# A change to a kernel

A Trainium2 kernel in raw Bass. Each change is traced through the code before it is run; then its result is given, and at the end why.

## The inputs

From the reference program:

~~~python
kernel_name = 'mk_adj_preln_d2_adj_r2_103d2d'
_drawn_inputs = setup_inputs
def setup_inputs(seed: int=0):
    np.random.seed(seed)
    _w = jnp.asarray
    def _rec_inputs():
        import jax
        import jax.numpy as jnp
        _gk = jax.random.key(seed)
        x = -0.000929 + 1 * jax.random.normal(jax.random.fold_in(_gk, 1), (4096, 128), jnp.float32)
        _w = (1.0 + jnp.arange(4096, dtype=jnp.float32)) ** (-0.5)
        _w = _w / _w.mean()
        _pij = jnp.clip(0.000976562 * _w[:, None] * _w[None, :], 0.0, 1.0)
        _a = jax.random.uniform(jax.random.fold_in(_gk, 2), (4096, 4096)) < _pij
        _a = jnp.logical_or(_a, jnp.eye(4096, dtype=bool))
        _af = _a.astype(jnp.float32)
        adj = _af
        return (x, adj)
    x, adj = _rec_inputs()
    def _L0_gnn_setup():
        import jax, jax.numpy as jnp
        import numpy as np
        N = 4096
        D = 128
        EDGE_P = 0.005
        key = jax.random.key(seed)
        kx, ka, kb = jax.random.split(key, 3)
        x = jax.random.normal(kx, (N, D), dtype=jnp.float32)
        adj = (jax.random.uniform(ka, (N, N)) < EDGE_P).astype(jnp.float32)
        adj = jnp.maximum(adj, jnp.eye(N, dtype=jnp.float32))
        beta = jax.random.uniform(kb, (1,), dtype=jnp.float32)
        return {'x': x, 'adj': adj, 'beta': beta}
    _L0_gnn_all = _L0_gnn_setup()
    _L0_gnn_in = {k: v for k, v in _L0_gnn_all.items() if k in ('beta',)}
    del _L0_gnn_all
    def _L1_gnn_setup():
        import jax, jax.numpy as jnp
        import numpy as np
        key = jax.random.key(seed)
        k1, k2, k3, k4 = jax.random.split(key, 4)
        n, in_dim, out_dim = (8192, 128, 128)
        h = jax.random.normal(k1, (n, in_dim), dtype=jnp.float32)
        adj = jax.random.uniform(k2, (n, n), dtype=jnp.float32)
        W_self = jax.random.normal(k3, (in_dim, out_dim), dtype=jnp.float32) * (1.0 / np.sqrt(in_dim))
        W_neigh = jax.random.normal(k4, (in_dim, out_dim), dtype=jnp.float32) * (1.0 / np.sqrt(in_dim))
        return {'h': h, 'adj': adj, 'W_self': W_self, 'W_neigh': W_neigh}
    _L1_gnn_all = _L1_gnn_setup()
    _L1_gnn_in = {k: v for k, v in _L1_gnn_all.items() if k in ('W_self', 'W_neigh')}
    del _L1_gnn_all
    return {'x': x, 'adj': adj, 'L0_gnn_beta': _L0_gnn_in['beta'], 'L1_gnn_W_self': _L1_gnn_in['W_self'], 'L1_gnn_W_neigh': _L1_gnn_in['W_neigh']}
def setup_inputs(seed=0):
    import zlib
    import numpy as np
    out = dict(_drawn_inputs(seed))
    spreads = {}
    factors = {}
    for name, (base, spread) in spreads.items():
        noise = np.random.default_rng([zlib.crc32(name.encode()), seed]).standard_normal(out[name].shape)
        drawn = base * np.exp(spread * noise) if base else spread * noise
        out[name] = jnp.asarray(drawn.astype(out[name].dtype))
    for name, factor in factors.items():
        out[name] = (out[name] * factor).astype(out[name].dtype)
    return out
~~~

## The kernel

This version passes the check below. Lines that stand in the diff are not repeated here, as marked.

~~~python
import concourse.bass as bass
from concourse import mybir
from contextlib import ExitStack
def gnn_program(nc, x_in, adj_in, beta_in, w_self_in, w_neigh_in, out):
    fp32, fp16, bf16, fp8 = mybir.dt.float32, mybir.dt.float16, mybir.dt.bfloat16, mybir.dt.float8e4
    u8 = mybir.dt.uint8
    ALU, ACT = mybir.AluOpType, mybir.ActivationFunctionType
    N, D = x_in.shape
    P = 128
    T = N // P
    ROWS = 512
    TPS = ROWS // P
    NS = N // ROWS
    PAIRS = T // 2
# ... lines 15 to 20 stand in the diff
    LN2 = 0.6931471805599453
    MASK = 2.0 ** 30
    EPS = 1e-5
    FP8_ONE, FP8_MINUS_ONE = 0x38, 0xB8
    TW = 2 * D + 1
    x_v = x_in.rearrange("(t p) d -> p t d", p=P)
    out_v = out.rearrange("(t p) d -> p t d", p=P)
    adj_v = adj_in.rearrange("(t p) j -> p t j", p=P)
    ctx = ExitStack()
    with ctx:
        def sb(name, shape, dt):
            return ctx.enter_context(nc.sbuf_tensor(name, shape, dt))
        def sem(name):
            return ctx.enter_context(nc.semaphore(name))
        adj_tb = sb("adj_t", [P, NS * T * ROWS], u8)
        x_sb = sb("x_sb", [P, T * D], fp32)
        table = sb("table", [P, T * TW], fp16)
        unit_t = sb("unit_t", [P, 2 * N], fp16)
        stage = sb("stage", [P, 2 * TPS * PW], fp32)
        adjm1b = sb("adjm1", [P, 2 * TPS * 2 * P], u8)
        e_hi = sb("e_hi", [P, 2 * 2 * ROWS], fp16)
        e_lo = sb("e_lo", [P, 2 * 2 * ROWS], fp16)
        acc_sb = sb("acc_sb", [P, TPS * TW], fp32)
        small = sb("small", [P, 48], fp32)
        scales2 = sb("scales2", [P, 2 * T], fp32)
        mask_id = sb("mask_id", [P, P], bf16)
        mean_h = sb("mean_h", [P, D], fp32)
        zeros_w = sb("zeros_w", [P, P], fp16)
        ps = ctx.enter_context(nc.psum_tensor("ps", [P, 8, 512], fp32))
        adj_t = adj_tb[:, :].bitcast(fp8)
        adjm1 = adjm1b[:, :].bitcast(fp8)
        room = [0]
        def early(count, dt):
            size = count * (2 if dt == fp16 else 4)
            ap = adj_t[:, room[0]:room[0] + size].bitcast(dt)
            room[0] += size
            return ap
        h_f = early(T * D, fp32)
        u_f = early(T * D, fp32)
        stats = early(T * 6, fp32)
        mv = early(T * 2, fp32)
        ident = early(P, fp32)
        ones_w = early(P, fp16)
        var_e, rstd, scale_h, bias_h, norm2, norm2_g, rnorm = [early(T, fp32) for _ in range(7)]
        neg_half = small[:, 32:40]
# ... lines 66 to 76 stand in the diff
        exp_bias = small[:, 3:4]
        b_sq = small[:, 4:5]
        b_zero = small[:, 5:6]
        b_inv = small[:, 6:7]
        b_keep = small[:, 7:8]
        b_pos = small[:, 8:9]
        no_edge = small[:, 12:16]
        den_s = small[:, 16:20]
        rden = small[:, 20:24]
        stats2 = small[:, 24:30]
# ... lines 87 to 92 stand in the diff
        acc_v = acc_sb[:, :].rearrange("p (t w) -> p t w", w=TW)
        XP = 4
        TX = T // XP
        s_x = [sem(f"x_loaded{i}") for i in range(XP)]
        s_beta = sem("beta_loaded")
        s_w = sem("weights_loaded")
        s_stage = [sem(f"stage_loaded{i}") for i in range(2)]
        s_out = sem("out_stored")
        s_ident = sem("ident_ready")
        s_first = sem("constants_ready")
        s_maskid = sem("mask_identity_ready")
        s_step = sem("dve_step")
        s_var = sem("variance_ready")
        s_rstd = sem("rstd_ready")
        s_scales = sem("scales_ready")
        s_h = sem("h_ready")
        s_norm2 = sem("norm2_ready")
        s_rnorm = sem("rnorm_ready")
        s_unit = sem("unit_ready")
        s_tp = sem("transposed")
# ... lines 113 to 119 stand in the diff
        s_ehi = sem("exp_hi_ready")
        s_exp = sem("exp_ready")
        s_elo = sem("exp_lo_ready")
        s_adjt = sem("adj_t_ready")
        s_pvhi = sem("pv_high_done")
        s_pvlo = sem("pv_low_done")
        s_evac = sem("acc_evacuated")
        s_den = sem("denominator_step")
        s_rows = sem("rows_step")
        s_pool_waited = sem("pool_waited")
        s_dve_waited = sem("dve_waited")
        s_var2 = sem("variance2_ready")
        s_pool2 = sem("pool_step2")
        s_rs2 = sem("scales2_ready")
        s_h2 = sem("h2_ready")
        s_hh2 = sem("table2_high_ready")
        s_tab2 = sem("table2_ready")
        s_ident2 = sem("ident2_ready")
# ... lines 138 to 143 stand in the diff
        s_res = sem("result_ready")
        RS = 8
        CREDIT = 2
        ONE = 1
# ... lines 148 to 158 stand in the diff
                        sp.wait_ge(s_adjm1, s * PAIRS + q * 4 + (2 * i - 4 + 2 + CREDIT_ADJ))
                        sp.dma_start(stage[:, i * TPS * PW:(i + 1) * TPS * PW].rearrange("p (t c) -> p t c", c=PW),
# ... lines 161 to 168 stand in the diff
                             x_sb[:, g * ROWS:(g + 1) * ROWS].rearrange("p (t d) -> p t d", d=D)).then_inc(s_out, 16)
            sp.wait_ge(s_out, 16 * NS)
        @block.gpsimd
        def _(pool):
            pool.memset(c_scale, HS).then_inc(s_first, 1)
            pool.memset(c_minus, -1.0).then_inc(s_first, 1)
            pool.memset(neg_half, -0.5).then_inc(s_first, 1)
            pool.memset(ident, 0.0).then_inc(s_ident, 1)
            pool.memset(ones_w, 1.0).then_inc(s_first, 1)
            pool.memset(zeros_w[:, :], 0.0).then_inc(s_first, 1)
            pool.memset(tab_v[:, :, 2 * D:TW], 1.0).then_inc(s_first, 1)
            pool.wait_ge(s_ident, 1)
            pool.affine_select(out=ident, in_=ident, compare_op=ALU.not_equal, fill=1.0, base=0,
                               pattern=[[-1, P]], channel_multiplier=1).then_inc(s_ident, 1)
            pool.wait_ge(s_first, 3)
            hv = h_f.rearrange("p (t d) -> p t d", d=D)
            def low_parts(g):
                a, b = g * TPS, (g + 1) * TPS
# ... lines 187 to 203 stand in the diff
                dst = adjm1b[:, half * TPS * 2 * P:(half + 1) * TPS * 2 * P].rearrange("p (t c) -> p t c", c=2 * P)
                pool.tensor_scalar(dst, src[:, :, half * 2 * P:(half + 1) * 2 * P], -FP8_MINUS_ONE, FP8_MINUS_ONE,
                                   ALU.mult, ALU.add).then_inc(s_adjm1, 1)
            def scales_of_x2(s):
                var, mean = var2[:, s * TPS:(s + 1) * TPS], mean2[:, s * TPS:(s + 1) * TPS]
                at = s * 3
                pool.wait_ge(s_var2, (s + 1) * TPS)
                pool.tensor_tensor(var, var, neg_half[:, 0:TPS], ALU.pow).then_inc(s_pool2, 1)
                pool.wait_ge(s_pool2, at + 1)
                pool.tensor_tensor(var, var, c_scale, ALU.mult).then_inc(s_pool2, 1)
                pool.wait_ge(s_pool2, at + 2)
                pool.tensor_tensor(mean, mean, var, ALU.mult).then_inc(s_pool2, 1)
                pool.wait_ge(s_pool2, at + 3)
                pool.tensor_tensor(mean, mean, c_minus, ALU.mult).then_inc(s_rs2, 1)
            for s in range(NS):
                with pool.Fori(0, PAIRS // UNROLL) as k:
                    for u in range(UNROLL):
                        if u % 2 == 0:
                            pool.wait_ge(s_stage[u // 2], (k + (s * (PIECES // 2) + 1)) * 16)
                        pool.wait_ge(s_scores, k * UNROLL + (s * PAIRS + u - 1 + CREDIT))
                        pool.sem_inc(s_pool_waited, 1)
                        convert(u)
                if s >= 2:
                    scales_of_x2(s - 2)
            scales_of_x2(NS - 2)
            pool.wait_ge(s_adjm1, NS * PAIRS + CREDIT_ADJ)
            pool.memset(ident2, 0.0).then_inc(s_ident2, 1)
            pool.wait_ge(s_ident2, 1)
            pool.affine_select(out=ident2, in_=ident2, compare_op=ALU.not_equal, fill=1.0, base=0,
                               pattern=[[-1, P]], channel_multiplier=1).then_inc(s_ident2, 1)
            scales_of_x2(NS - 1)
        @block.scalar
        def _(act):
            act.preload_act_table(ACT.Exp)
            def unit_high(g):
                act.wait_ge(s_tp, g + 1)
                act.activation(unit_t[:, g * ROWS:(g + 1) * ROWS], ps[:, 4 + g % 4, :], ACT.Copy).then_inc(s_uhi, 1)
            for i in range(XP):
                act.wait_ge(s_scales, i + 1)
# ... lines 243 to 258 stand in the diff
                        n = s * PAIRS + k * UNROLL + u
                        bank = 4 + 2 * (u % 2)
                        hi = e_hi[:, (u % 2) * 2 * ROWS:(u % 2 + 1) * 2 * ROWS]
                        sc = ps[:, bank:bank + 2, :].rearrange("p a b -> p (a b)")
                        act.wait_ge(s_scores, n + 1 + CREDIT)
                        act.wait_ge(s_pvhi, n - 1 + CREDIT)
                        act.wait_ge(s_adjt, n - 1 + CREDIT)
                        act.activation(hi, sc, ACT.Exp, bias=exp_bias, scale=exp_scale).then_inc(s_ehi, 1)
                        act.activation(sc, sc, ACT.Exp, bias=exp_bias, scale=exp_scale).then_inc(s_exp, 1)
            for t in range(T):
                if t % TPS == 0:
                    act.wait_ge(s_rs2, t // TPS + 1)
# ... lines 271 to 282 stand in the diff
            def then(ins):
                steps[0] += 1
                ins.then_inc(s_step, 1)
                dve.wait_ge(s_step, steps[0])
            mv_v = mv.rearrange("p (t c) -> p t c", c=2)
            def variances(i):
                dve.wait_ge(s_x[i], 16)
                for t in range(i * TX, (i + 1) * TX):
                    last = dve.bn_stats(stats[:, t * 6:(t + 1) * 6], x_sb[:, t * D:(t + 1) * D])
                then(last)
                for t in range(i * TX, (i + 1) * TX):
                    last = dve.bn_aggr(mv[:, t * 2:(t + 1) * 2], stats[:, t * 6:(t + 1) * 6])
                then(last)
                dve.tensor_scalar(var_e[:, i * TX:(i + 1) * TX], mv_v[:, i * TX:(i + 1) * TX, 1], EPS, None,
                                  ALU.add).then_inc(s_var, 1)
            def scales(i):
                part = slice(i * TX, (i + 1) * TX)
                dve.wait_ge(s_rstd, i + 1)
                then(dve.tensor_scalar(scale_h[:, part], rstd[:, part], HS, None, ALU.mult))
                dve.scalar_tensor_tensor(bias_h[:, part], mv_v[:, part, 0], -1.0, scale_h[:, part],
                                         ALU.mult, ALU.mult).then_inc(s_scales, 1)
            def norms(i):
                part = slice(i * TX, (i + 1) * TX)
                for t in range(i * TX, (i + 1) * TX):
                    dve.wait_ge(s_h, t + 1)
                    last = dve.tensor_tensor_reduce(
                        out=u_f[:, t * D:(t + 1) * D], in0=h_f[:, t * D:(t + 1) * D], in1=h_f[:, t * D:(t + 1) * D],
# ... lines 310 to 320 stand in the diff
                                  unit_t[:, g * ROWS:(g + 1) * ROWS], ALU.subtract).then_inc(s_ulo, 1)
            dve.sem_inc(s_adjm1, CREDIT_ADJ)
            dve.sem_inc(s_pvhi, CREDIT)
            dve.sem_inc(s_pvlo, CREDIT)
            dve.sem_inc(s_adjt, CREDIT)
# ... lines 326 to 335 stand in the diff
            then(dve.tensor_scalar(b_keep, b_sq, 1e-36, None, ALU.is_gt))
            then(dve.scalar_tensor_tensor(beta_s, beta, b_keep, b_zero, ALU.mult, ALU.add))
            then(dve.reciprocal(b_inv, beta_s))
            then(dve.tensor_scalar(exp_scale, beta_s, 1.0 / (HS * HS), None, ALU.mult))
            then(dve.tensor_scalar(b_pos, beta, 0.0, None, ALU.max))
# ... lines 341 to 370 stand in the diff
                ne, den, r = no_edge[:, 0:1], den_s[:, 0:1], rden[:, 0:1]
                if step == 0:
                    dve.wait_ge(s_evac, done + ONE)
                    dve.tensor_scalar(ne, acc(2 * D, 1), 0.0, None, ALU.is_equal).then_inc(s_rows, 1)
                    after(1)
                    dve.scalar_tensor_tensor(den, acc(2 * D, 1), HS, ne, ALU.mult, ALU.add).then_inc(s_rows, 1)
                    after(2)
                    dve.reciprocal(r, den).then_inc(s_rows, 1)
                if step == 1:
                    after(3)
                    dve.scalar_tensor_tensor(x_row, acc(0, D), r, x_row, ALU.mult, ALU.add).then_inc(s_rows, 1)
                if step == 2:
                    after(4)
                    dve.scalar_tensor_tensor(x_row, acc(D, D), r, x_row, ALU.mult, ALU.add).then_inc(s_rows, 1)
                    after(5)
                    dve.scalar_tensor_tensor(x_row, mean_h[:, :], ne, x_row, ALU.mult, ALU.add).then_inc(s_rows, 1)
                if step == 3:
                    after(6)
                    dve.bn_stats(stats2, x_row).then_inc(s_rows, 1)
                    after(7)
                    dve.sem_inc(s_dve_waited, 1)
                    dve.bn_aggr(mv2, stats2).then_inc(s_rows, 1)
                    after(8)
                    dve.tensor_copy(mean_dst, mv2[:, 0:1])
                    dve.tensor_scalar(var_dst, mv2[:, 1:2], EPS, None, ALU.add).then_inc(s_var2, 1)
            with dve.Fori(0, NS) as s:
                with dve.Fori(0, PAIRS // UNROLL) as k:
                    for u in range(UNROLL):
                        n = s * PAIRS + k * UNROLL + u
                        bank = 4 + 2 * (u % 2)
                        sl = slice((u % 2) * 2 * ROWS, (u % 2 + 1) * 2 * ROWS)
                        dve.wait_ge(s_ehi, n + 1)
                        dve.tensor_scalar(adj_tb[:, bass.ds(s * T * ROWS + k * UNROLL * 2 * ROWS + u * 2 * ROWS, 2 * ROWS)],
                                          e_hi[:, sl], 0.0, FP8_ONE, ALU.is_gt, ALU.mult).then_inc(s_adjt, 1)
                        dve.wait_ge(s_exp, n + 1)
                        dve.wait_ge(s_pvlo, n - 1 + CREDIT)
                        dve.tensor_tensor(e_lo[:, sl], ps[:, bank:bank + 2, :].rearrange("p a b -> p (a b)"),
                                          e_hi[:, sl], ALU.subtract).then_inc(s_elo, 1)
                        with dve.If(s > 0):
                            prev = nc.s_assert_within(s - 1, 0, NS - 2,
                                skip_runtime_bounds_check_because="the branch is taken from the second supertile on")
                            finish_rows(u, s, x_sb[:, bass.ds(prev * ROWS + k * D, D)],
                                        lambda at, size: acc_sb[:, bass.ds(k * TW + at, size)],
# ... lines 414 to 419 stand in the diff
                a, b = g * TPS, (g + 1) * TPS
                dve.wait_ge(s_h2, (g + 1) * TPS)
                dve.tensor_copy(tab_v[:, a:b, D:2 * D], h2_v[:, a:b, :]).then_inc(s_hh2, 1)
# ... lines 423 to 442 stand in the diff
                                             ALU.mult)
                then(last)
# ... lines 445 to 453 stand in the diff
            for g in range(NS):
                pe.wait_ge(s_unit, (g + 1) * TPS)
                if g >= 4:
                    pe.wait_ge(s_ulo, g - 3)
                for t in range(TPS):
                    at = (g * TPS + t) * D
                    last = pe.transpose(ps[:, 4 + g % 4, t * P:(t + 1) * P], u_f[:, at:at + D], ident)
                last.then_inc(s_tp, 1)
            pe.wait_ge(s_ulo, NS)
            pe.wait_ge(s_maskid, 1)
            def scores(s, pair, par, n):
                pe.wait_ge(s_elo, n - 1 + CREDIT)
                pe.wait_ge(s_adjm1, n + 1 + CREDIT_ADJ)
                for c in range(2):
                    dst = ps[:, 4 + 2 * par + c, :]
                    ch = pair * (2 * P) + c * P
                    hi_j, lo_j = unit_t[:, bass.ds(ch, P)], unit_t[:, bass.ds(N + ch, P)]
                    hi_i, lo_i = unit_t[:, bass.ds(s * ROWS, ROWS)], unit_t[:, bass.ds(N + s * ROWS, ROWS)]
                    pe.matmul(dst, lo_j, hi_i, start=True, stop=False)
                    pe.matmul(dst, hi_j, lo_i, start=False, stop=False)
                    pe.matmul(dst, hi_j, hi_i, start=False, stop=False)
                    for t in range(TPS):
                        at = (par * TPS + t) * 2 * P + c * P
                        last = pe.matmul(dst[:, t * P:(t + 1) * P], adjm1[:, at:at + P], mask_id[:, :],
                                         start=False, stop=(t == TPS - 1))
                last.then_inc(s_scores, 1)
            def attend(part, pair, par, n, end=False):
                high = part is e_hi
                lo = 0 if high else D
                if high:
                    pe.wait_ge(s_ehi, n + 1)
                else:
                    pe.wait_ge(s_elo, n + 1 + CREDIT)
                for c in range(2):
                    mov = table[:, bass.ds((pair * 2 + c) * TW + lo, TW - lo)]
                    for t in range(TPS):
                        at = par * 2 * ROWS + c * ROWS + t * P
                        last = pe.matmul(ps[:, t, lo:TW], part[:, at:at + P], mov, start=False, stop=end and c == 1)
# ... lines 492 to 501 stand in the diff
                        n = s * PAIRS + k * UNROLL + u
                        if not (end and u == UNROLL - 1):
                            scores(s, k * UNROLL + (u + 1), (u + 1) % 2, n + 1)
                        else:
                            with pe.If(s < NS - 1):
                                scores(nc.s_assert_within(s + 1, 1, NS - 1, skip_runtime_bounds_check_because=
                                    "the branch is not taken in the last supertile"), 0, 0, n + 1)
                        if first and u == 0:
                            pe.wait_ge(s_evac, s + ONE)
                            for t in range(TPS):
                                pe.matmul(ps[:, t, 0:TW], zeros_w[:, :], tab(0), start=True, stop=False)
                        attend(e_hi, k * UNROLL + u, u % 2, n)
# ... lines 514 to 537 stand in the diff
                if g >= 2:
                    pe.wait_ge(s_res, g - 1)
                for b in range(T):
                    if g == 0 and b % TPS == 0:
                        pe.wait_ge(s_tab2, b // TPS + 1)
                    for t in range(TPS):
                        at = (g * T + b) * ROWS + t * P
                        last = pe.matmul(ps[:, 4 * (g % 2) + t, 0:TW], adj_t[:, at:at + P], tab(b),
                                         start=(b == 0), stop=(b == T - 1))
# ... lines 547 to 559 stand in the diff
    import concourse.bacc as _bacc
    from concourse import mybir as _mybir
    from concourse.bass_utils import run_bass_kernel_spmd as _run
    nc = _bacc.Bacc("TRN2", target_bir_lowering=False, num_devices=1)
    arrays, args = {}, []
    for name in _INS:
        a = _np.ascontiguousarray(inputs[name])
        arrays[f"in_{name}_dram"] = a
        args.append(nc.dram_tensor(f"in_{name}_dram", a.shape, _mybir.dt.from_np(a.dtype), kind="ExternalInput").ap())
    shape = inputs["x"].shape
    args.append(nc.dram_tensor("out_0_dram", shape, _mybir.dt.float32, kind="ExternalOutput").ap())
    gnn_program(nc, *args)
    r = _run(nc, [arrays], core_ids=[0])
    return r.results[0]["out_0_dram"]
~~~

## The check

Each version is built for the chip and then run in the instruction-level simulator with its race detector on. The run must end, and the outputs must be finite and agree with the reference within bounds. A version can fail by a data race, a semaphore race, a deadlock, NaN or inf, wrong values, a read of memory that it has not written, or a refusal by the build. The simulator fills memory that was never written with NaN and refuses most reads of bytes that still belong to an earlier tile.

## Change 1, to the kernel above

~~~diff
--- before.py
+++ after.py
@@ -15,6 +15,7 @@
     PIECES = PAIRS // 2
     PW = 4 * P
     UNROLL = 4
+    WS = 1024.0
     HS = 256.0
     CREDIT_ADJ = 3
     E_BITS = 14
@@ -66,11 +67,18 @@
         c_scale = small[:, 40:44]
         c_minus = small[:, 44:48]
         h2_f = unit_t[:, :].bitcast(fp32)
-        w_cat = stage[:, 0:2 * D]
-        ident2 = stage[:, 256:384]
-        neigh = stage[:, 512:1024]
-        neigh_t = stage[:, 1024:1536]
-        h2_t = stage[:, 1536:2048]
+        room2 = [0]
+        def late(count, dt):
+            size = count * (2 if dt == fp16 else 4) // 4
+            ap = stage[:, room2[0]:room2[0] + size]
+            room2[0] += size
+            return ap if dt == fp32 else ap.bitcast(dt)
+        w_in = late(2 * D, fp32)
+        w_hi, w_lo = late(2 * D, fp16), late(2 * D, fp16)
+        ident2 = late(P, fp16)
+        neigh = late(ROWS, fp32)
+        neigh_p = late(2 * ROWS, fp16)
+        parts_t = late(4 * ROWS, fp16)
         beta = small[:, 0:1]
         beta_s = small[:, 1:2]
         exp_scale = small[:, 2:3]
@@ -87,6 +95,8 @@
         mv2 = small[:, 30:32]
         mean2 = scales2[:, 0:T]
         var2 = scales2[:, T:2 * T]
+        def post_bank(g):
+            return 4 * (g % 2) if g < NS - 1 else 4 * ((g + 1) % 2)
         def tab(t, lo=0, hi=TW):
             return table[:, t * TW + lo:t * TW + hi]
         tab_v = table[:, :].rearrange("p (t w) -> p t w", w=TW)
@@ -113,7 +123,8 @@
         s_uhi = sem("unit_hi_ready")
         s_ulo = sem("unit_lo_ready")
         s_hh = sem("table_high_ready")
-        s_tab = sem("table_ready")
+        s_tab = sem("table_low_by_gpsimd")
+        s_tab_v = sem("table_low_by_vector")
         s_cs = sem("colsum_ready")
         s_adjm1 = sem("adjm1_ready")
         s_scores = sem("scores_ready")
@@ -138,6 +149,7 @@
         s_agg = sem("agg_ready")
         s_aggden = sem("agg_step")
         s_neigh = sem("neigh_ready")
+        s_wsplit = sem("weights_split")
         s_post_t = sem("post_transposed")
         s_post_c = sem("post_copied")
         s_post_m = sem("post_multiplied")
@@ -148,11 +160,10 @@
         block = ctx.enter_context(nc.Block())
         @block.sync
         def _(sp):
+            sp.dma_start(beta, beta_in.partition_broadcast(P)).then_inc(s_beta, 16)
             for i in range(XP):
                 sp.dma_start(x_sb[:, i * TX * D:(i + 1) * TX * D].rearrange("p (t d) -> p t d", d=D),
                              x_v[:, TX * i:TX * (i + 1), :]).then_inc(s_x[i], 16)
-                if i == 0:
-                    sp.dma_start(beta, beta_in.partition_broadcast(P)).then_inc(s_beta, 16)
             with sp.Fori(0, NS) as s:
                 with sp.Fori(0, PIECES // 2) as q:
                     for i in range(2):
@@ -161,8 +172,8 @@
                                      adj_v[:, bass.ds(s * TPS, TPS), bass.ds(q * 2 * PW + i * PW, PW)]
                                      ).then_inc(s_stage[i], 16)
             sp.wait_ge(s_adjm1, NS * PAIRS + CREDIT_ADJ)
-            sp.dma_start(w_cat[:, 0:D], w_neigh_in).then_inc(s_w, 16)
-            sp.dma_start(w_cat[:, D:2 * D], w_self_in).then_inc(s_w, 16)
+            sp.dma_start(w_in[:, 0:D], w_neigh_in).then_inc(s_w, 16)
+            sp.dma_start(w_in[:, D:2 * D], w_self_in).then_inc(s_w, 16)
             for g in range(NS):
                 sp.wait_ge(s_res, g + 1)
                 sp.dma_start(out_v[:, g * TPS:(g + 1) * TPS, :],
@@ -187,17 +198,26 @@
                 pool.wait_ge(s_hh, g + 1)
                 pool.tensor_tensor(tab_v[:, a:b, 0:D], hv[:, a:b, :], tab_v[:, a:b, D:2 * D], ALU.subtract
                                    ).then_inc(s_tab, 1)
-            for i in range(XP + 1):
+            def units(i):
+                for t in range(i * TX, (i + 1) * TX):
+                    pool.tensor_scalar(u_f[:, t * D:(t + 1) * D], h_f[:, t * D:(t + 1) * D], rnorm[:, t:t + 1], HS,
+                                       ALU.mult, ALU.mult).then_inc(s_unit, 1)
+            def inverse_roots(i):
                 if i < XP:
                     part = slice(i * TX, (i + 1) * TX)
                     pool.wait_ge(s_var, i + 1)
                     pool.tensor_tensor(rstd[:, part], var_e[:, part], neg_half, ALU.pow).then_inc(s_rstd, 1)
-                if i >= 1:
-                    part = slice((i - 1) * TX, i * TX)
-                    pool.wait_ge(s_norm2, i)
+                if i >= 2:
+                    part = slice((i - 2) * TX, (i - 1) * TX)
+                    pool.wait_ge(s_norm2, i - 1)
                     pool.tensor_tensor(rnorm[:, part], norm2_g[:, part], neg_half, ALU.pow).then_inc(s_rnorm, 1)
-            for g in range(NS):
-                low_parts(g)
+                    pool.wait_ge(s_rnorm, i - 1)
+                    units(i - 2)
+            for i in range(XP + 2):
+                inverse_roots(i)
+                if i >= 3:
+                    low_parts(2 * i - 6)
+                    low_parts(2 * i - 5)
             def convert(u):
                 slot, half = u // 2, u % 2
                 src = stage[:, slot * TPS * PW:(slot + 1) * TPS * PW].rearrange("p (t c) -> p t c", c=PW)
@@ -243,16 +263,11 @@
                 for t in range(i * TX, (i + 1) * TX):
                     act.activation(h_f[:, t * D:(t + 1) * D], x_sb[:, t * D:(t + 1) * D], ACT.Relu,
                                    bias=bias_h[:, t:t + 1], scale=scale_h[:, t:t + 1]).then_inc(s_h, 1)
-                    if t % TPS == TPS - 1:
-                        a, b = t - TPS + 1, t + 1
-                        act.wait_ge(s_h, t + 1)
-                        act.activation(tab_v[:, a:b, D:2 * D], h_f.rearrange("p (t d) -> p t d", d=D)[:, a:b, :],
-                                       ACT.Copy).then_inc(s_hh, 1)
-                if i >= 1:
-                    unit_high(2 * i - 2)
-                    unit_high(2 * i - 1)
-            unit_high(NS - 2)
-            unit_high(NS - 1)
+                if i == 3:
+                    unit_high(0)
+                    unit_high(1)
+            for g in range(2, NS):
+                unit_high(g)
             with act.Fori(0, NS) as s:
                 with act.Fori(0, PAIRS // UNROLL) as k:
                     for u in range(UNROLL):
@@ -271,12 +286,13 @@
                 act.activation(h2_f[:, t * D:(t + 1) * D], x_sb[:, t * D:(t + 1) * D], ACT.Relu,
                                bias=mean2[:, t:t + 1], scale=var2[:, t:t + 1]).then_inc(s_h2, 1)
             for g in range(NS):
-                b0 = 4 * (g % 2)
-                act.wait_ge(s_post_t, g + 1)
+                b0 = post_bank(g)
                 if g >= 1:
                     act.wait_ge(s_post_m, g)
-                act.activation(neigh_t, ps[:, b0, :], ACT.Copy).then_inc(s_post_c, 1)
-                act.activation(h2_t, ps[:, b0 + 1, :], ACT.Copy, scale=1.0 / HS).then_inc(s_post_c, 1)
+                for i in range(2):
+                    act.wait_ge(s_post_t, 2 * g + i + 1)
+                    act.activation(parts_t[:, i * 2 * ROWS:(i + 1) * 2 * ROWS], ps[:, b0 + i, :].bitcast(fp16), ACT.Copy
+                                   ).then_inc(s_post_c, 1)
         @block.vector
         def _(dve):
             steps = [0]
@@ -310,11 +326,9 @@
                         scale=1.0, scalar=0.0, op0=ALU.mult, op1=ALU.add, accum_out=norm2[:, t:t + 1])
                 then(last)
                 dve.tensor_scalar(norm2_g[:, part], norm2[:, part], 1e-20, None, ALU.max).then_inc(s_norm2, 1)
-            def units(i):
-                dve.wait_ge(s_rnorm, i + 1)
-                for t in range(i * TX, (i + 1) * TX):
-                    dve.tensor_scalar(u_f[:, t * D:(t + 1) * D], h_f[:, t * D:(t + 1) * D], rnorm[:, t:t + 1], HS,
-                                      ALU.mult, ALU.mult).then_inc(s_unit, 1)
+            def table_high(g):
+                dve.tensor_copy(tab_v[:, g * TPS:(g + 1) * TPS, D:2 * D],
+                                h_f.rearrange("p (t d) -> p t d", d=D)[:, g * TPS:(g + 1) * TPS, :]).then_inc(s_hh, 1)
             def unit_low(g):
                 dve.wait_ge(s_uhi, g + 1)
                 dve.tensor_tensor(unit_t[:, N + g * ROWS:N + (g + 1) * ROWS], ps[:, 4 + g % 4, :],
@@ -326,10 +340,6 @@
             dve.sem_inc(s_elo, CREDIT)
             dve.sem_inc(s_scores, CREDIT)
             dve.sem_inc(s_rows, TPS * RS)
-            variances(0)
-            scales(0)
-            variances(1)
-            scales(1)
             dve.wait_ge(s_beta, 16)
             then(dve.tensor_tensor(b_sq, beta, beta, ALU.mult))
             then(dve.tensor_scalar(b_zero, b_sq, 1e-36, 1e-18, ALU.is_le, ALU.mult))
@@ -341,30 +351,38 @@
             then(dve.tensor_scalar(exp_bias, b_pos, -1.0, E_BITS * LN2, ALU.mult, ALU.add))
             dve.wait_ge(s_ident, 2)
             dve.tensor_scalar(mask_id[:, :], ident, b_inv, MASK * HS * HS, ALU.mult, ALU.mult).then_inc(s_maskid, 1)
+            variances(0)
+            variances(1)
+            scales(0)
+            variances(2)
+            scales(1)
             norms(0)
-            variances(2)
+            table_high(0)
+            table_high(1)
+            variances(3)
             scales(2)
-            units(0)
             norms(1)
-            variances(3)
+            table_high(2)
+            table_high(3)
             scales(3)
-            units(1)
+            norms(2)
+            table_high(4)
+            table_high(5)
             unit_low(0)
             unit_low(1)
-            norms(2)
-            unit_low(2)
-            unit_low(3)
-            units(2)
             norms(3)
-            unit_low(4)
-            unit_low(5)
-            units(3)
-            unit_low(6)
-            unit_low(7)
-            dve.wait_ge(s_cs, 1)
-            then(dve.tensor_scalar(mean_h[:, :], ps[:, 0, 0:D], 1.0 / (HS * N), None, ALU.mult))
-            dve.scalar_tensor_tensor(mean_h[:, :], ps[:, 0, D:2 * D], 1.0 / (HS * N), mean_h[:, :],
-                                     ALU.mult, ALU.add).then_inc(s_evac, ONE)
+            table_high(6)
+            table_high(7)
+            for g in range(2, NS - 2):
+                unit_low(g)
+            for g in range(NS - 2, NS):
+                dve.wait_ge(s_hh, g + 1)
+                dve.tensor_tensor(tab_v[:, g * TPS:(g + 1) * TPS, 0:D],
+                                  h_f.rearrange("p (t d) -> p t d", d=D)[:, g * TPS:(g + 1) * TPS, :],
+                                  tab_v[:, g * TPS:(g + 1) * TPS, D:2 * D], ALU.subtract).then_inc(s_tab_v, 1)
+            unit_low(NS - 2)
+            unit_low(NS - 1)
+            dve.sem_inc(s_evac, ONE)
             def finish_rows(step, done, x_row, acc, at, mean_dst, var_dst):
                 def after(i):
                     dve.wait_ge(s_rows, at + i)
@@ -414,6 +432,10 @@
                                         (s * TPS + k) * RS, mean2[:, bass.ds(prev * TPS + k, 1)],
                                         var2[:, bass.ds(prev * TPS + k, 1)])
                 dve.wait_ge(s_pvlo, s * PAIRS + (PAIRS + CREDIT))
+                dve.sem_inc(s_dve_waited, 1)
+                with dve.If(s < 1):
+                    dve.wait_ge(s_cs, 1)
+                    dve.tensor_scalar(mean_h[:, :], ps[:, 0, 3 * D:4 * D], 1.0 / (HS * N), None, ALU.mult)
                 dve.tensor_copy(acc_v, ps[:, 0:TPS, 0:TW]).then_inc(s_evac, 1)
             h2_v = h2_f.rearrange("p (t d) -> p t d", d=D)
             def second_table(g):
@@ -423,20 +445,47 @@
                 dve.wait_ge(s_hh2, g + 1)
                 dve.tensor_tensor(tab_v[:, a:b, 0:D], h2_v[:, a:b, :], tab_v[:, a:b, D:2 * D], ALU.subtract
                                   ).then_inc(s_tab2, 1)
+            last_rows = [x_sb[:, (T - TPS + t) * D:(T - TPS + t + 1) * D] for t in range(TPS)]
             second_table(0)
+            dve.wait_ge(s_evac, NS + ONE)
+            then(dve.tensor_scalar(no_edge, acc_v[:, :, 2 * D], 0.0, None, ALU.is_equal))
+            then(dve.scalar_tensor_tensor(den_s, acc_v[:, :, 2 * D], HS, no_edge, ALU.mult, ALU.add))
+            then(dve.reciprocal(rden, den_s))
             for t in range(TPS):
-                for u in range(UNROLL):
-                    tn = T - TPS + t
-                    finish_rows(u, NS, x_sb[:, tn * D:(tn + 1) * D],
-                                lambda at, size: acc_sb[:, t * TW + at:t * TW + at + size],
-                                (NS * TPS + t) * RS, mean2[:, tn:tn + 1], var2[:, tn:tn + 1])
-            for g in range(1, NS):
+                last = dve.scalar_tensor_tensor(last_rows[t], acc_v[:, t, 0:D], rden[:, t:t + 1], last_rows[t],
+                                                ALU.mult, ALU.add)
+            then(last)
+            second_table(1)
+            for t in range(TPS):
+                last = dve.scalar_tensor_tensor(last_rows[t], acc_v[:, t, D:2 * D], rden[:, t:t + 1], last_rows[t],
+                                                ALU.mult, ALU.add)
+            then(last)
+            second_table(2)
+            for t in range(TPS):
+                last = dve.scalar_tensor_tensor(last_rows[t], mean_h[:, :], no_edge[:, t:t + 1], last_rows[t],
+                                                ALU.mult, ALU.add)
+            then(last)
+            last_st = acc_sb[:, 0:TPS * 6]
+            last_mv = acc_sb[:, TPS * 6:TPS * 8].rearrange("p (t c) -> p t c", c=2)
+            for t in range(TPS):
+                last = dve.bn_stats(last_st[:, t * 6:(t + 1) * 6], last_rows[t])
+            then(last)
+            for t in range(TPS):
+                last = dve.bn_aggr(last_mv[:, t, :], last_st[:, t * 6:(t + 1) * 6])
+            then(last)
+            then(dve.tensor_copy(mean2[:, T - TPS:T], last_mv[:, :, 0]))
+            dve.tensor_scalar(var2[:, T - TPS:T], last_mv[:, :, 1], EPS, None, ALU.add).then_inc(s_var2, TPS)
+            for g in range(3, NS - 1):
                 second_table(g)
+            dve.wait_ge(s_w, 32)
+            then(dve.tensor_scalar(w_hi, w_in, WS, None, ALU.mult))
+            dve.scalar_tensor_tensor(w_lo, w_in, WS, w_hi, ALU.mult, ALU.subtract).then_inc(s_wsplit, 1)
+            second_table(NS - 1)
             xg = x_sb[:, :].rearrange("p (g r) -> p g r", r=ROWS)
             for g in range(NS):
                 b0 = 4 * (g % 2)
                 dve.wait_ge(s_agg, g + 1)
-                then(dve.tensor_scalar(den_s, ps[:, b0:b0 + 4, 2 * D], 1.0, HS, ALU.max, ALU.mult))
+                then(dve.tensor_scalar(den_s, ps[:, b0:b0 + 4, 2 * D], 1.0, None, ALU.max))
                 then(dve.reciprocal(rden, den_s))
                 for t in range(TPS):
                     last = dve.tensor_scalar(neigh[:, t * D:(t + 1) * D], ps[:, b0 + t, 0:D], rden[:, t:t + 1], None,
@@ -445,9 +494,13 @@
                 for t in range(TPS):
                     last = dve.scalar_tensor_tensor(neigh[:, t * D:(t + 1) * D], ps[:, b0 + t, D:2 * D],
                                                     rden[:, t:t + 1], neigh[:, t * D:(t + 1) * D], ALU.mult, ALU.add)
-                last.then_inc(s_neigh, 1)
+                then(last)
+                then(dve.tensor_copy(neigh_p[:, 0:ROWS], neigh))
+                dve.tensor_tensor(neigh_p[:, ROWS:2 * ROWS], neigh, neigh_p[:, 0:ROWS], ALU.subtract
+                                  ).then_inc(s_neigh, 1)
                 dve.wait_ge(s_post_m, g + 1)
-                dve.tensor_tensor(xg[:, g, :], ps[:, b0 + 2, :], xg[:, g, :], ALU.add).then_inc(s_res, 1)
+                dve.scalar_tensor_tensor(xg[:, g, :], ps[:, post_bank(g) + 2, :], 1.0 / (HS * WS), xg[:, g, :],
+                                         ALU.mult, ALU.add).then_inc(s_res, 1)
         @block.tensor
         def _(pe):
             pe.wait_ge(s_ident, 2)
@@ -492,10 +545,8 @@
                 last.then_inc(s_pvhi if high else s_pvlo, 1)
             scores(0, 0, 0, 0)
             pe.wait_ge(s_first, 6)
-            pe.wait_ge(s_tab, NS)
-            for t in range(T):
-                last = pe.matmul(ps[:, 0, 0:TW], ones_w, tab(t), start=(t == 0), stop=(t == T - 1))
-            last.then_inc(s_cs, 1)
+            pe.wait_ge(s_tab, NS - 2)
+            pe.wait_ge(s_tab_v, 2)
             with pe.Fori(0, NS) as s:
                 def body(k, first, end):
                     for u in range(UNROLL):
@@ -514,24 +565,44 @@
                         if not (first and u == 0):
                             attend(e_lo, k * UNROLL + (u - 1), (u - 1) % 2, n - 1)
                     if end:
+                        with pe.If(s < 1):
+                            for t in range(T):
+                                for lo in (0, D):
+                                    last = pe.matmul(ps[:, 0, 3 * D:4 * D], ones_w[:, :], tab(t, lo, lo + D),
+                                                     start=False, stop=False, skip_group_check=True)
+                            last.then_inc(s_cs, 1)
                         attend(e_lo, PAIRS - 1, (PAIRS - 1) % 2, n, end=True)
                 body(0, True, False)
                 with pe.Fori(1, PAIRS // UNROLL - 1) as k:
                     body(k, False, False)
                 body(PAIRS // UNROLL - 1, False, True)
-            def post_transpose(g):
-                pe.wait_ge(s_neigh, g + 1)
-                for src, bank in ((neigh, 0), (h2_f[:, g * ROWS:(g + 1) * ROWS], 1)):
+            def post_transpose(g, which):
+                if which == 0 and g == NS - 1:
+                    pe.wait_ge(s_res, NS - 1)
+                else:
+                    pe.wait_ge(s_neigh, g + 1)
+                dst = ps[:, post_bank(g) + which, :].bitcast(fp16)
+                for part in range(2):
                     for t in range(TPS):
-                        last = pe.transpose(ps[:, 4 * (g % 2) + bank, t * P:(t + 1) * P], src[:, t * D:(t + 1) * D], ident2)
+                        if which == 1:
+                            src = neigh_p[:, part * ROWS + t * D:part * ROWS + (t + 1) * D]
+                        else:
+                            src = tab(g * TPS + t, D - part * D, 2 * D - part * D)
+                        at = part * ROWS + t * P
+                        last = pe.transpose(dst[:, at:at + P], src, ident2)
                 last.then_inc(s_post_t, 1)
-            def post_multiply(g):
-                pe.wait_ge(s_post_c, 2 * g + 2)
+            def post_multiply(g, which):
+                pe.wait_ge(s_post_c, 2 * g + which + 1)
+                w = slice(D - which * D, 2 * D - which * D)
                 for t in range(TPS):
-                    dst = ps[:, 4 * (g % 2) + 2, t * P:(t + 1) * P]
-                    pe.matmul(dst, neigh_t[:, t * P:(t + 1) * P], w_cat[:, 0:D], start=True, stop=False)
-                    last = pe.matmul(dst, h2_t[:, t * P:(t + 1) * P], w_cat[:, D:2 * D], start=False, stop=True)
-                last.then_inc(s_post_m, 1)
+                    at = which * 2 * ROWS + t * P
+                    high, low = parts_t[:, at:at + P], parts_t[:, at + ROWS:at + ROWS + P]
+                    for i, (a, b) in enumerate(((low, w_hi), (high, w_lo), (high, w_hi))):
+                        last = pe.matmul(ps[:, post_bank(g) + 2, t * P:(t + 1) * P], a, b[:, w],
+                                         start=(which == 0 and t == 0 and i == 0), stop=(which == 1 and i == 2),
+                                         skip_group_check=True)
+                if which == 1:
+                    last.then_inc(s_post_m, 1)
             pe.wait_ge(s_evac, NS + ONE)
             pe.wait_ge(s_adjt, NS * PAIRS + CREDIT)
             for g in range(NS):
@@ -547,13 +618,19 @@
                     if g >= 1 and b == T // 4:
                         if g == 1:
                             pe.wait_ge(s_ident2, 2)
-                            pe.wait_ge(s_w, 32)
-                        post_transpose(g - 1)
+                            pe.wait_ge(s_wsplit, 1)
+                        post_transpose(g - 1, 0)
+                        post_transpose(g - 1, 1)
                     if g >= 1 and b == T // 2:
-                        post_multiply(g - 1)
+                        post_multiply(g - 1, 0)
+                        post_multiply(g - 1, 1)
+                    if g == NS - 1 and b == T * 3 // 4:
+                        post_transpose(g, 0)
+                    if g == NS - 1 and b == T - 2:
+                        post_multiply(g, 0)
                 last.then_inc(s_agg, 1)
-            post_transpose(NS - 1)
-            post_multiply(NS - 1)
+            post_transpose(NS - 1, 1)
+            post_multiply(NS - 1, 1)
 _INS = ["x", "adj", "L0_gnn_beta", "L1_gnn_W_self", "L1_gnn_W_neigh"]
 def kernel(**inputs):
     import numpy as _np
~~~

### Trace

1. Hunks in order.
- Constant `WS = 1024.0`. `stage` aliases are replaced by `late(...)`: `w_in`, `w_hi`, `w_lo`, `ident2`, `neigh`, `neigh_p`, `parts_t`. `post_bank(g)` is added, as are semaphores `s_tab_v` and `s_wsplit`.
- Sync: the beta DMA goes first; weights land in `w_in`.
- GpSimd: `units` moves here, `inverse_roots` runs over 6 trips, `low_parts` covers groups 0..5.
- Scalar: the table copy leaves; `unit_high` is regrouped; the post stage copies two fp16 banks into `parts_t`.
- Vector: `table_high`, the low parts of groups 6 and 7, a reordered prologue, `mean_h` taken inside the supertile loop, batched last rows, a weight split, an fp16 split of `neigh`, a new final scale.
- Tensor: the column sum moves to bank 0 columns 384..511 at the end of supertile 0; post transposes and multiplies are split by `which`.

2. `late` layout, in fp32 words of `stage`: `w_in` 0..256, `w_hi` 256..384, `w_lo` 384..512, `ident2` 512..576, `neigh` 576..1088, `neigh_p` 1088..1600, `parts_t` 1600..2112. `stage` has 2*4*512 = 4096 words. Do the late writers meet the last `convert` reads? Sync and GpSimd both wait `s_adjm1, NS * PAIRS + CREDIT_ADJ`. Vector writes follow `dve.wait_ge(s_w, 32)`, and Scalar's `parts_t` follows `s_post_t`, which follows `s_neigh` or `s_wsplit`. All are ordered.

3. Can the prologue deadlock? Vector runs variances 0 and 1, then `scales(0)` needs `s_rstd` 1, which GpSimd gives at i=0 from `s_var` 1. `scales(1)` needs 2 and gets it at i=1. At i=2 GpSimd takes `s_var` 3 (variances(2) precedes scales(1)), gives `s_rstd` 3, then waits `s_norm2` 1. `norms(0)` needs only Scalar's h of part 0.
`scales(3)` needs `s_rstd` 4, given at i=3 after `units(0)`; it needs `s_var` 4, which lies before `scales(2)`. At i=3 `s_norm2` 2 comes from `norms(1)`, before `scales(3)`, and `low_parts(0)`, `low_parts(1)` need `s_hh` 2. Open so far on no cycle.

4. Middle and last trips. `unit_low(0)` needs `s_uhi` 1: Scalar reaches `unit_high(0)` after h of part 3, released by `scales(3)`, which is already behind Vector. Tensor group 0 needs `s_unit` 4 from `units(0)`. Next, `norms(3)` releases `units(3)` at i=5. `low_parts(4)`, `(5)` need `s_hh` 6, issued before `unit_low(0)`. Tensor group 4 needs `s_ulo` 1 and group 7 needs 4; `unit_low(2)` and `(3)` need groups 2 and 3 only. The chain ends.

5. GpSimd `units` reads `rnorm` written by GpSimd: `pool.wait_ge(s_rnorm, i - 1)` with i=2 asks 1, the count after that write. The discarded output of `norms` lies in `u_f`, and `s_norm2` orders it before the overwrite. The h data arrive through the same wait.

6. `h_f` is bytes 0..16384 of `adj_tb`, which Vector overwrites in supertile 0. Could that beat GpSimd's `low_parts`, since `scores(0, 0, 0, 0)` precedes the `s_tab` wait? The first `s_ehi` needs scores, which need `s_adjm1` 4, thus `convert(0)`, issued after all `low_parts`. Each Q7 core takes its share in order and completion needs all eight, as the Trainium skill's GPSIMD page states, so `convert(0)` complete means the reads are over. Vector's own `h_f` reads come before `unit_low(NS - 1)`, and Tensor waits for its `s_ulo` before the scores that lead to the first `s_ehi`, for which Vector waits before it overwrites.

7. `ones_w` sits at bytes 34304..34560, in the range of supertile 2. Its new late read is at the end of supertile 0, and Vector waits `s_cs` there before supertile 2. No overwrite comes early.

8. Column sum, all `start=False`: does it add to stale data? At s=0 `pe.matmul(ps[:, t, 0:TW], zeros_w..., start=True` clears the bits of all of bank 0, per the Trainium skill's PSUM page. Columns 384..511 are touched by nobody else, so the first matmul overwrites and the other 63 add. `attend` uses columns 0..256. The sum is HS times sum h, and `1.0 / (HS * N)` fits. Vector's read precedes the `acc_v` copy that increments `s_evac`; Tensor's next write to bank 0 waits for it. `finish_rows` at s=1 waits `s_evac` 2, so `mean_h` is landed.

9. `dve.sem_inc(s_evac, ONE)` is a sequencer increment and signals no completion. What relied on it? Only the first zero matmul on banks 0..3, now unread before. Banks 4..7 are guarded by `s_ulo`.

10. Last rows. `s_evac` NS+1 orders `acc_sb`; each round ends in `then(last)`. `last_st` and `last_mv` use `acc_sb` columns 0..32 after all reads. `s_var2`: 7*4 + 4 = 32, which `scales_of_x2(NS - 1)` asks. An increment of 4 on a compute instruction is unusual: the skill's quick reference says compute semaphores step by 1. It gives no refusal for a larger one; a residue of doubt remains here. `second_table(1)` and `(2)` need `s_rs2` 2 and 3, produced from earlier rows, so no cycle.

11. Post, g=0..6. Transposes: fp16 in, fp16 identity, fp16 view of one bank, 2*4*128 = 1024 halves = 2048 bytes; pairs are aligned, as the PSUM page asks of 2-byte transposes. `which` 0 takes the table's high then low columns, `which` 1 takes `neigh_p`; `parts_t` and the weight slice (`D:2D` self, `0:D` neighbour) agree with that. Banks b0 and b0+1 are free after `s_neigh`. Scalar rewrites `parts_t` only after `s_post_m` g. Vector rewrites `neigh_p` only after `s_post_m`.

12. Does a single `start` in bank b0+2 serve four column blocks? It clears the bank; t=1..3 find clear bits and overwrite first, then add. Between `which` 0 and 1 at g=7 only banks 4..7 and 1 are written, so the open group keeps its bits.

13. g=7: `post_bank` is 0. `pe.wait_ge(s_res, NS - 1)` at b=24 asks 7; the multiply of group 6 was issued at b=16, so Vector can finish group 6 without `s_agg` 8. Scalar needs `s_post_t` 15 and `s_post_m` 7, both behind. `post_multiply(7, 0)` asks `s_post_c` 15; the last asks 16. Vector reads banks 4..7 while Scalar and Tensor use 0..2.

14. Scale: table and `neigh` carry HS (`den_s` drops HS), weights carry WS, and the result is multiplied by `1.0 / (HS * WS)`. Magnitudes near 1300 and a few hundred stay inside fp16; the dropped low-by-low product is tiny.

15. Nothing found fails. The riskiest new access is the column sum beside the open bank-0 group, closed by the zero matmul's `start=True` and by `dve.wait_ge(s_cs, 1)` before the `s_evac` copy. The forecast is a pass, with the increment by TPS as the main doubt.

Verdict before the run: it passes the check (chance of passing: 80 in 100).

### Result

The version passed the check.

## Why change 1 passed

A near version failed with a data race:

~~~text
PsumBankConflict: PSUM bank conflict (core 0): PE WRITE(ps) and the earlier DVE READ(ps) both use PSUM bank 0, partitions 0-31, and nothing orders them: the earlier instruction is DVE instruction #766 and engine PE is only synchronized with DVE instructions through #759.
[cut]
~~~

From that version to this one:

~~~diff
--- before.py
+++ after.py
@@ -578,8 +578,8 @@
                 body(PAIRS // UNROLL - 1, False, True)
             def post_transpose(g, which):
-                if which == 1:
+                if which == 0 and g == NS - 1:
+                    pe.wait_ge(s_res, NS - 1)
+                else:
                     pe.wait_ge(s_neigh, g + 1)
-                elif g == NS - 1:
-                    pe.wait_ge(s_res, NS - 1)
                 dst = ps[:, post_bank(g) + which, :].bitcast(fp16)
                 for part in range(2):
~~~

The place that the near version broke is the reuse of Vector's operand banks. In trip g=1, at b=8, Tensor runs `post_transpose(g - 1, 0)`, which writes bank `post_bank(0)` = 0. That bank holds the sums of group 0's tile t=0, which Vector may still be reading for `den_s` and for both `neigh` passes. The transposed source is the table, ready long before, so the data alone imposes no wait; only the bank's reuse does.

The `else` branch supplies it: `pe.wait_ge(s_neigh, g + 1)`. `s_neigh` rises after `neigh_p`, and the `then(last)` before it covers the PSUM reads. For g=7 with `which` 0, the bank is 0 again, while group 7 accumulates in banks 4..7; `s_res` 7 covers group 6's reads.

The near version waited on `s_neigh` only for `which == 1`, so `which` 0 of groups 0..6 had no wait of its own. Its message names a PE write and DVE read #766 in bank 0, with PE synchronized only through #759. Likely #759 is the last `s_tab2` increment and #766 the second `neigh` pass at t=0, seven Vector instructions later. The message settles the conflict; the Trainium skill's PSUM page gives the rule: engines must be ordered by bank and quadrant.

On a chip. No chip run of this version is shown, and a pass in the simulator leaves that open.

The trace in hindsight. The forecast was right. Step 11 decided it: "Banks b0 and b0+1 are free after `s_neigh`", with step 13 covering the `s_res` branch for g=7. Step 15 named the column sum as riskiest, which is another access than the one the near version broke.

Step 2 is false in "`parts_t` 1600..2112": `late(4 * ROWS, fp16)` takes 2048*2//4 = 1024 words, so it ends at 2624, still within 4096.

The pass settles step 10's doubt over the increment by TPS for the build and the simulator, not for a chip. No step rested on a left-out line.

To carry over. When a transpose or matmul is moved to reuse a PSUM bank, check that it waits for the other engine's last read of that bank, even when its own source has been ready for long; check each branch of the wait and each group.
